# A change to a kernel

A Trainium2 kernel in Tile for eight cores. Each change is traced through the code before it is run; then its result is given, and at the end why.

## The inputs

From the reference program:

~~~python
kernel_name = 'mk_xattn_ffn_d1_seqx_r4_89651b'
~~~

The reference program's inputs, by name, type and shape, before any split over the cores:

~~~text
x: bfloat16 [4, 512, 256]
ctx_1024: bfloat16 [4, 512, 256]
L0_xattn_Wq: bfloat16 [256, 256]
L0_xattn_bq: bfloat16 [256]
L0_xattn_Wk: bfloat16 [256, 256]
L0_xattn_bk: bfloat16 [256]
L0_xattn_Wv: bfloat16 [256, 256]
L0_xattn_bv: bfloat16 [256]
L0_xattn_Wo: bfloat16 [256, 256]
L0_xattn_bo: bfloat16 [256]
L0_ffn_gate_w: bfloat16 [8, 256]
L0_ffn_gate_b: bfloat16 [8]
L0_ffn_w0: bfloat16 [8, 512, 256]
L0_ffn_b0: bfloat16 [8, 512]
L0_ffn_w1: bfloat16 [8, 512, 256]
L0_ffn_b1: bfloat16 [8, 512]
L0_ffn_w2: bfloat16 [8, 256, 512]
L0_ffn_b2: bfloat16 [8, 256]
~~~

## The kernel

This version passes the check below.

~~~python
import numpy as np
from concourse import bass, mybir
BF = mybir.dt.bfloat16
F16 = mybir.dt.float16
F32 = mybir.dt.float32
ALU = mybir.AluOpType
ACT = mybir.ActivationFunctionType
AX = mybir.AxisListType
GROUP = [list(range(8))]
def input_shard_spec():
    cores = ("core_a", "core_b", "hbm")
    batch = ("core_a", "core_b")
    return {
        "x": (batch, None, None),
        "ctx_1024": (batch, None, None),
        "L0_ffn_w0": (cores, None, None),
        "L0_ffn_w1": (cores, None, None),
        "L0_ffn_w2": (cores, None, None),
    }
def _tables():
    t = np.arange(256)
    blocks = []
    for f in (np.arange(2, 257, 2), np.arange(1, 256, 2)):
        ang = 2 * np.pi * (np.outer(t, f) % 512) / 512
        sin = np.sin(ang)
        sin[:, f == 256] = 0.0
        blocks.append((np.cos(ang), sin, np.where(f == 256, 0.5, 1.0)))
    fwd = np.stack([np.concatenate([c, s], axis=1) for c, s, _ in blocks], axis=1) / 16.0
    fwd = fwd.reshape(2, 128, 2, 256).transpose(1, 0, 2, 3)
    inv = np.stack([(m * w).T / 16.0 for i in range(2) for m, w in ((b[i], b[2]) for b in blocks)], axis=0)
    inv = inv.transpose(1, 0, 2)
    heads = (np.arange(128)[:, None] // 16 == np.arange(8)[None, :]).astype(np.float64)
    heads = np.stack([heads, -heads], axis=1)
    sgn = np.zeros((2, 128, 6, 16))
    for half in range(2):
        for blk, v in enumerate((1, 1 - 2 * half, 1, 1 - 2 * half, -1, 2 * half - 1)):
            sgn[half, :, blk] = 16.0 * v
    first = np.concatenate([fwd.reshape(128, 1024), np.eye(128), heads.reshape(128, 16)], axis=1)
    c = lambda a: np.ascontiguousarray(a).astype(np.float16)
    return c(first), c(inv), c(sgn)
def kernel(tc, ins, outs):
    nc = tc.nc
    first_np, inv_np, sgn_np = _tables()
    first_d = nc.inline_tensor(first_np, name="dft_fwd")
    inv_d = nc.inline_tensor(inv_np, name="dft_inv")
    sgn_d = nc.inline_tensor(sgn_np, name="half_sign")
    ET = mybir.EngineType
    with tc.sbuf_pool(name="sb", bufs=1) as sb, tc.sbuf_pool(name="wk", bufs=3) as wk, tc.psum_pool(
        name="ps", bufs=6
    ) as ps, tc.psum_pool(name="po", bufs=2) as po, tc.manual_schedule(
        engines={ET.PE, ET.Activation, ET.DVE, ET.SP}
    ):
        def bank(shape, dt, name):
            return ps.tile(shape, dt, name=name, tag="b")
        def copy(eng, dst, src):
            if eng is nc.scalar:
                nc.scalar.copy(dst, src)
            else:
                eng.tensor_copy(dst, src)
        x = sb.tile([128, 4, 256], BF, name="x")
        ctx = sb.tile([128, 4, 256], BF, name="ctx")
        first = sb.tile([128, 1168], F16, name="first")
        fwd = first[:, 0:1024].rearrange("p (a e c) -> p a e c", a=2, e=2)
        id16 = first[:, 1024:1152]
        heads = first[:, 1152:1168].rearrange("p (s h) -> p s h", s=2)
        inv = sb.tile([128, 4, 256], F16, name="inv")
        sgn = sb.tile([128, 6, 16], F16, name="sgn")
        xo = sb.tile([128, 2, 256], BF, name="xo")
        id32 = sb.tile([128, 128], F32, name="id32")
        idneg = sb.tile([16, 16], F16, name="idneg")
        idbf = sb.tile([128, 128], BF, name="idbf")
        wq, wk_, wv, wo = (sb.tile([128, 2, 256], BF, name="nat" + n) for n in "qkvo")
        wnat = [wq, wk_, wv, wo]
        rows = sb.tile([80, 128], BF, name="rows")
        bv = sb.tile([1, 256], BF, name="bv")
        bo = sb.tile([1, 256], BF, name="bo")
        b2 = sb.tile([8, 256], BF, name="b2")
        gbb = sb.tile([128, 8], BF, name="gbb")
        w0n = sb.tile([128, 4, 256], BF, name="w0n")
        w1n = sb.tile([128, 4, 256], BF, name="w1n")
        w2n = sb.tile([128, 2, 512], BF, name="w2n")
        def rows128(ap):
            return ap.rearrange("(a p) d -> p a d", p=128)
        nc.sync.dma_start(out=x[:], in_=rows128(ins["x"][0]))
        nc.scalar.dma_start(out=ctx[:], in_=rows128(ins["ctx_1024"][0]))
        nc.sync.dma_start(out=first[:], in_=first_d[:, :])
        for i, n in ((1, "Wk"), (0, "Wq")):
            nc.sync.dma_start(out=wnat[i][:], in_=rows128(ins["L0_xattn_" + n]))
        nc.sync.dma_start(out=w0n[:], in_=rows128(ins["L0_ffn_w0"][0]))
        nc.sync.dma_start(out=w1n[:], in_=rows128(ins["L0_ffn_w1"][0]))
        nc.sync.dma_start(out=inv[:], in_=inv_d[:, :, :])
        nc.sync.dma_start(out=wv[:], in_=rows128(ins["L0_xattn_Wv"]))
        nc.sync.dma_start(out=w2n[:], in_=rows128(ins["L0_ffn_w2"][0]))
        nc.sync.dma_start(out=rows[0:32], in_=ins["L0_ffn_b0"].rearrange("e (k p) -> (e k) p", p=128))
        nc.sync.dma_start(out=rows[32:64], in_=ins["L0_ffn_b1"].rearrange("e (k p) -> (e k) p", p=128))
        nc.sync.dma_start(out=rows[64:80], in_=ins["L0_ffn_gate_w"].rearrange("e (k p) -> (e k) p", p=128))
        nc.sync.dma_start(out=bv[:], in_=ins["L0_xattn_bv"][None, :])
        half = nc.sync.partition_id() & 1
        nc.sync.dma_start(out=sgn[:], in_=sgn_d[bass.ds(half, 1)].rearrange("o p b h -> (o p) b h"))
        nc.sync.dma_start(out=wo[:], in_=rows128(ins["L0_xattn_Wo"]))
        nc.sync.dma_start(out=xo[:], in_=rows128(ins["x"][0, bass.ds(half * 256, 256), :]))
        nc.sync.dma_start(out=bo[:], in_=ins["L0_xattn_bo"][None, :])
        nc.sync.dma_start(out=b2[:], in_=ins["L0_ffn_b2"][:, :])
        nc.sync.dma_start(out=gbb[:], in_=ins["L0_ffn_gate_b"][None, :].broadcast_to([128, 8]))
        warm = sb.tile([128, 256], F16, name="warm")
        nc.vector.memset(warm[:], 0.0)
        eps = sb.tile([128, 1], F32, name="eps")
        nc.vector.memset(eps[:], 1e-5)
        one = sb.tile([128, 1], F16, name="one")
        nc.vector.memset(one[:], 1.0)
        row1 = sb.tile([16, 128], F32, name="row1")
        nc.vector.memset(row1[:], 1.0)
        row1b = sb.tile([1, 128], BF, name="row1b")
        nc.vector.memset(row1b[:], 1.0)
        mhalf = sb.tile([128, 2], F32, name="mhalf")
        nc.gpsimd.memset(mhalf[:], -0.5)
        two = sb.tile([128, 2, 8], F32, name="two")
        nc.gpsimd.memset(two[:], 3.0e38)
        tiny = sb.tile([128, 4], F32, name="tiny")
        nc.scalar.activation(tiny[:, 0:1], eps[:], ACT.Sqrt)
        def fill(n):
            p = bank([128, 256], F32, "fill")
            for _ in range(n):
                nc.tensor.matmul(p[:], warm[:, 0:128], warm[:], start=True, stop=True)
        fill(26)
        st = sb.tile([128, 4, 6], F32, name="st")
        mv = sb.tile([128, 4, 2], F32, name="mv")
        sd = sb.tile([128, 4], F32, name="sd")
        rs = sb.tile([128, 4], F32, name="rs")
        nmr = sb.tile([128, 4], F32, name="nmr")
        ceo = sb.tile([128, 2, 2, 256], F16, name="ceo")
        xeo = sb.tile([128, 2, 2, 256], F16, name="xeo")
        xn = sb.tile([128, 4, 256], F16, name="xn")
        nc.gpsimd.tensor_copy(idbf[:], id16)
        nc.gpsimd.tensor_tensor(ceo[:, 1], ctx[:, 0:2], ctx[:, 2:4], ALU.subtract)
        nc.gpsimd.tensor_copy(id32[:], id16)
        nc.gpsimd.tensor_scalar(idneg[:], id16[0:16, 0:16], -1.0, None, ALU.mult)
        for a in range(4):
            nc.vector.bn_stats(st[:, a], x[:, a])
        nc.vector.tensor_tensor(ceo[:, 0], ctx[:, 0:2], ctx[:, 2:4], ALU.add)
        for a in range(4):
            nc.vector.bn_aggr(mv[:, a], st[:, a])
        nc.scalar.activation(sd[:], mv[:, :, 1], ACT.Sqrt, bias=eps[:])
        nc.vector.reciprocal(rs[:], sd[:])
        nc.vector.scalar_tensor_tensor(nmr[:], mv[:, :, 0], -1.0, rs[:], ALU.mult, ALU.mult)
        for a in (2, 3):
            nc.scalar.activation(xn[:, a], x[:, a], ACT.Identity, bias=nmr[:, a : a + 1], scale=rs[:, a : a + 1])
        for a in (0, 1):
            nc.vector.tensor_scalar(xn[:, a], x[:, a], mv[:, a, 0:1], rs[:, a : a + 1], ALU.subtract, ALU.mult)
        nc.vector.tensor_tensor(xeo[:, 0], xn[:, 0:2], xn[:, 2:4], ALU.add)
        nc.vector.tensor_tensor(xeo[:, 1], xn[:, 0:2], xn[:, 2:4], ALU.subtract)
        wT = [sb.tile([128, 2, 256], F16, name="wT%d" % i) for i in range(4)]
        wop = sb.tile([128, 2, 256], BF, name="wop")
        def transpose_w(i, eng):
            pt = bank([128, 2, 2, 128], BF, "pt")
            for a in range(2):
                for b in range(2):
                    src = wop[:, a] if i == 3 else wnat[i][:, a]
                    nc.tensor.transpose(pt[:, b, a], src[:, b * 128 : (b + 1) * 128], idbf[:])
            src, dst = pt[:].rearrange("p b a c -> p b (a c)"), wT[i][:]
            if i == 2:
                src, dst = src.rearrange("p b (h d) -> p b h d", d=16), dst.rearrange("p b (d h) -> p b h d", h=16)
            copy(eng, dst, src)
        xh = sb.tile([128, 2, 2, 2, 128], F16, name="xh")
        ch = sb.tile([128, 2, 2, 2, 128], F16, name="ch")
        def forward(src, dst, engs):
            for k in range(2):
                p = bank([128, 2, 256], F32, "pf")
                for eo in range(2):
                    for a in range(2):
                        nc.tensor.matmul(
                            p[:, eo],
                            src[:, eo, a, k * 128 : (k + 1) * 128],
                            fwd[:, a, eo],
                            start=(a == 0),
                            stop=(a == 1),
                        )
                copy(
                    engs[k],
                    dst[:, k].rearrange("p c e f -> p e c f"),
                    p[:].rearrange("p e (c f) -> p e c f", c=2),
                )
        q = sb.tile([128, 2, 512], F16, name="q")
        kk = sb.tile([128, 2, 512], F16, name="kk")
        v = sb.tile([128, 4, 256], F16, name="v")
        def project(i, src, dst, engs):
            for c in range(2):
                p = bank([128, 512], F32, "pq")
                for k in range(2):
                    nc.tensor.matmul(
                        p[:],
                        wT[i][:, k, c * 128 : (c + 1) * 128],
                        src[:, k].rearrange("p c e f -> p (c e f)"),
                        start=(k == 0),
                        stop=(k == 1),
                    )
                copy(engs[c], dst[:, c], p[:])
        mine = sb.tile([128, 2048], BF, name="mine")
        mine2 = sb.tile([128, 1024], BF, name="mine2")
        every = sb.tile([128, 8, 2048], BF, name="every")
        every2 = sb.tile([128, 8, 1024], BF, name="every2")
        m0 = mine[:, 0:1024].rearrange("p (k h) -> p k h", k=2)
        m1 = mine[:, 1024:2048].rearrange("p (k h) -> p k h", k=2)
        m2 = mine2[:].rearrange("p (k d) -> p k d", k=4)
        def transpose_e(src, dst, na, nb, engs):
            for b in range(nb):
                pt = bank([128, na, 128], BF, "pt")
                for a in range(na):
                    nc.tensor.transpose(pt[:, a], src[:, a, b * 128 : (b + 1) * 128], idbf[:])
                copy(engs[b], dst[:, b, :], pt[:].rearrange("p a c -> p (a c)"))
        forward(ceo, ch, (nc.scalar, nc.scalar))
        transpose_w(1, nc.scalar)
        transpose_w(0, nc.vector)
        forward(xeo, xh, (nc.vector, nc.scalar))
        project(1, ch, kk, (nc.scalar, nc.scalar))
        transpose_e(w0n, m0, 4, 2, (nc.vector, nc.scalar))
        project(0, xh, q, (nc.vector, nc.scalar))
        transpose_e(w1n, m1, 4, 2, (nc.scalar, nc.scalar))
        transpose_w(2, nc.scalar)
        fill(3)
        nc.scalar.activation(tiny[:, 1:2], sd[:, 0:1], ACT.Exp)
        z1 = sb.tile([128, 2, 512], F16, name="z1")
        z2 = sb.tile([128, 2, 512], F16, name="z2")
        pr = bank([128, 4, 16], F32, "pr")
        for c in range(2):
            nc.vector.tensor_mul(z1[:, c], q[:, c], kk[:, c])
            nc.vector.tensor_mul(z2[:, c, 0:256], q[:, c, 0:256], kk[:, c, 256:512])
            nc.vector.tensor_mul(z2[:, c, 256:512], q[:, c, 256:512], kk[:, c, 0:256])
        for c in range(2):
            hs = slice(c * 8, c * 8 + 8)
            for eo in range(2):
                co = slice(eo * 128, eo * 128 + 128)
                si = slice(256 + eo * 128, 256 + eo * 128 + 128)
                nc.tensor.matmul(pr[:, eo, hs], z1[:, c, co], heads[:, 0], start=True, stop=False)
                nc.tensor.matmul(pr[:, eo, hs], z1[:, c, si], heads[:, 0], start=False, stop=True)
                nc.tensor.matmul(pr[:, 2 + eo, hs], z2[:, c, co], heads[:, 1], start=True, stop=False)
                nc.tensor.matmul(pr[:, 2 + eo, hs], z2[:, c, si], heads[:, 0], start=False, stop=True)
        r = sb.tile([128, 4, 16], F16, name="r")
        rneg = sb.tile([128, 2, 16], F16, name="rneg")
        nc.vector.tensor_copy(r[:], pr[:])
        nc.vector.tensor_scalar(rneg[:], pr[:].rearrange("p (c e) h -> p e c h", e=2)[:, 1], -1.0, None, ALU.mult)
        pcs = [bank([16, 256], F32, "pc") for hf in range(2)]
        for hf in range(2):
            for k in range(4):
                lhs = rneg[:, k // 2] if (hf == 1 and k % 2 == 1) else r[:, k]
                nc.tensor.matmul(pcs[hf][:], lhs, inv[:, k, :], start=(k == 0), stop=(k == 3))
        m16 = sb.tile([16, 16], F32, name="m16")
        m8 = sb.tile([16, 8], F32, name="m8")
        for hf in range(2):
            nc.vector.max(m16[:, 8 * hf : 8 * hf + 8], pcs[hf][:])
        nc.vector.max(m8[:], m16[:])
        nm = sb.tile([16, 1], F32, name="nm")
        nc.vector.tensor_scalar(nm[:], m8[:, 0:1], -1.0, None, ALU.mult)
        ex = sb.tile([16, 512], F32, name="ex")
        for hf in range(2):
            nc.scalar.activation(ex[:, hf * 256 : hf * 256 + 256], pcs[hf][:], ACT.Exp, bias=nm[:])
        for g in range(2):
            p = bank([128, 2, 256], F32, "pv")
            for f in range(2):
                for k in range(2):
                    nc.tensor.matmul(p[:, f], ch[:, k, g, f], wT[2][:, k, :], start=(k == 0), stop=(k == 1))
            nc.scalar.copy(v[:, 2 * g : 2 * g + 2], p[:])
        pm = bank([128, 2], F32, "pm")
        for k in range(2):
            for a in range(2):
                nc.tensor.matmul(
                    pm[:, k : k + 1],
                    ceo[:, 0, a, k * 128 : (k + 1) * 128],
                    one[:],
                    start=(a == 0),
                    stop=(a == 1),
                )
        mctx = sb.tile([128, 2], F16, name="mctx")
        nc.scalar.mul(mctx[:], pm[:], 1.0 / 512)
        nc.gpsimd.tensor_copy(
            wop[:].rearrange("p a (d h) -> p a d h", h=16), wo[:].rearrange("p a (h d) -> p a d h", d=16)
        )
        bvp = sb.tile([1, 256], BF, name="bvp")
        nc.gpsimd.tensor_copy(bvp[:].rearrange("p (d h) -> p d h", h=16), bv[:].rearrange("p (h d) -> p d h", d=16))
        s = sb.tile([16, 512], F16, name="s")
        ssum = sb.tile([16, 2], F32, name="ssum")
        for hf in range(2):
            hs = slice(hf * 256, hf * 256 + 256)
            nc.vector.scalar_tensor_tensor(
                s[:, hs], pcs[hf][:], m8[:, 2:3], ex[:, hs], ALU.is_ge, ALU.mult, accum_out=ssum[:, hf : hf + 1]
            )
        dg = sb.tile([16, 2, 16], F32, name="dg")
        for hf in range(2):
            nc.vector.tensor_scalar(dg[:, hf], id32[0:16, 0:16], ssum[:, hf : hf + 1], None, ALU.mult)
        fill(9)
        pst = bank([128, 2, 2, 16], F32, "pst")
        for eo in range(2):
            for a in range(2):
                nc.tensor.matmul(
                    pst[:, eo, a], s[:, a * 128 : (a + 1) * 128], id16[0:16, 0:16], start=True, stop=False
                )
                nc.tensor.matmul(
                    pst[:, eo, a],
                    s[:, 256 + a * 128 : 384 + a * 128],
                    idneg[:] if eo else id16[0:16, 0:16],
                    start=False,
                    stop=True,
                )
        psum = bank([128, 16], F32, "psum")
        for hf in range(2):
            nc.tensor.matmul(psum[:], row1[:], dg[:, hf], start=(hf == 0), stop=(hf == 1))
        sT = sb.tile([128, 2, 2, 16], F16, name="sT")
        nc.vector.tensor_copy(sT[:], pst[:])
        rsum = sb.tile([128, 16], F32, name="rsum")
        nc.vector.reciprocal(rsum[:], psum[:])
        sgr = sb.tile([128, 6, 16], F32, name="sgr")
        nc.vector.tensor_mul(sgr[:], sgn[:], rsum[:, None, :].broadcast_to([128, 6, 16]))
        psf = bank([128, 4, 16], F32, "psf")
        for cs in range(2):
            for eo in range(2):
                for a in range(2):
                    nc.tensor.matmul(
                        psf[:, 2 * cs + eo],
                        fwd[:, a, eo, cs * 128 : (cs + 1) * 128],
                        sT[:, eo, a],
                        start=(a == 0),
                        stop=(a == 1),
                    )
        sf = sb.tile([128, 6, 16], F16, name="sf")
        nc.vector.tensor_mul(sf[:, 0:4], psf[:], sgr[:, 0:4])
        nc.vector.tensor_mul(sf[:, 4:6], psf[:, 2:4], sgr[:, 4:6])
        pm = bank([128, 2], F32, "pm")
        for c in range(2):
            nc.tensor.matmul(pm[:, c : c + 1], bvp[:, c * 128 : (c + 1) * 128], one[0:1, :], start=True, stop=False)
            for k in range(2):
                nc.tensor.matmul(
                    pm[:, c : c + 1],
                    wT[2][:, k, c * 128 : (c + 1) * 128],
                    mctx[:, k : k + 1],
                    start=False,
                    stop=(k == 1),
                )
        vb = sb.tile([128, 2], F32, name="vb")
        nc.scalar.copy(vb[:], pm[:])
        transpose_w(3, nc.scalar)
        transpose_e(w2n, m2, 2, 4, (nc.scalar,) * 4)
        with tc.collective(replica_groups=GROUP, shared_outs=[every[:], every2[:]], sems=2) as cc:
            ra, rb = cc.sems
            inc = cc.remote_dma_broadcast_einops(every[:], mine[:], remote_sem=ra, repeat="R p f -> S p R f")
            inc2 = cc.remote_dma_broadcast_einops(every2[:], mine2[:], remote_sem=rb, repeat="R p f -> S p R f")
            cc.wait_inc(ra, inc, acquire=[every[:]])
            cc.wait_inc(rb, inc2, acquire=[every2[:]])
        cols = sb.tile([128, 64], F32, name="cols")
        gw = sb.tile([128, 2, 8], BF, name="gw")
        pt = bank([128, 80], BF, "pt")
        nc.tensor.transpose(pt[:], rows[:], idbf[0:80, 0:80])
        nc.scalar.copy(cols[:], pt[:, 0:64])
        nc.scalar.copy(gw[:], pt[:, 64:80].rearrange("p (e k) -> p k e", k=2))
        nc.scalar.activation(tiny[0:16, 2:3], ex[:, 0:1], ACT.Silu)
        pws = [po.tile([128, 256], F32, name="pw", tag="o") for a in range(2)]
        for a in range(2):
            nc.tensor.matmul(pws[a][:], idbf[:], xo[:, a], start=True, stop=False)
            nc.tensor.matmul(pws[a][:], row1b[:], bo[:], start=False, stop=False)
        y = sb.tile([128, 4, 256], F16, name="y")
        t = sb.tile([128, 4, 256], F16, name="t")
        def dh(ap):
            return ap.rearrange("p e (d h) -> p e d h", h=16)
        def spread(ap):
            return ap[:, :, None, :].broadcast_to([128, 2, 16, 16])
        sr, si, sn = spread(sf[:, 0:2]), spread(sf[:, 2:4]), spread(sf[:, 4:6])
        vr, vi = dh(v[:, 0:2]), dh(v[:, 2:4])
        at = sb.tile([128, 2, 256], F16, name="at")
        pas = [bank([128, 256], F32, "pa") for c in range(2)]
        parts = ((y[:, 0:2], vr, sr, 0), (t[:, 0:2], vi, sn, 0), (y[:, 2:4], vi, sr, 2), (t[:, 2:4], vr, si, 2))
        for i, (dst, vv, ss, k0) in enumerate(parts):
            nc.vector.tensor_mul(dh(dst), vv, ss)
            if i == 2:
                fill(1)
            for c in range(2):
                for k in range(2):
                    nc.tensor.matmul(
                        pas[c][:],
                        dst[:, k, c * 128 : (c + 1) * 128],
                        inv[:, k0 + k, :],
                        start=(i == 0 and k == 0),
                        stop=(i == 3 and k == 1),
                    )
        nc.scalar.activation(at[:, 0], pas[0][:], ACT.Identity, bias=vb[:, 0:1])
        nc.vector.tensor_scalar(at[:, 1], pas[1][:], vb[:, 1:2], None, ALU.add)
        xm = sb.tile([128, 2, 256], F32, name="xm")
        st2 = sb.tile([128, 2, 6], F32, name="st2")
        mv2 = sb.tile([128, 2, 2], F32, name="mv2")
        ve2 = sb.tile([128, 2], F32, name="ve2")
        rs2 = sb.tile([128, 2], F32, name="rs2")
        xn2 = sb.tile([128, 2, 256], F32, name="xn2")
        xtb = sb.tile([128, 2, 256], BF, name="xtb")
        xlo = sb.tile([128, 2, 256], BF, name="xlo")
        fill(4)
        for a in range(2):
            for c in range(2):
                nc.tensor.matmul(
                    pws[a][:], at[:, c, a * 128 : (a + 1) * 128], wT[3][:, c, :], start=False, stop=(c == 1)
                )
            nc.vector.bn_stats(st2[:, a], pws[a][:])
            nc.vector.bn_aggr(mv2[:, a], st2[:, a])
            nc.vector.tensor_scalar(ve2[:, a : a + 1], mv2[:, a, 1:2], 1e-5, None, ALU.add)
            nc.gpsimd.tensor_tensor(rs2[:, a : a + 1], ve2[:, a : a + 1], mhalf[:, 0:1], ALU.pow)
        for a in range(2):
            nc.vector.tensor_scalar(xn2[:, a], pws[a][:], mv2[:, a, 0:1], rs2[:, a : a + 1], ALU.subtract, ALU.mult)
        for a in range(2):
            nc.scalar.copy(xm[:, a], pws[a][:])
        fill(16)
        pxs = [bank([128, 256], F32, "px") for k in range(2)]
        for a in range(2):
            if a == 1:
                fill(3)
            for k in range(2):
                nc.tensor.transpose(
                    pxs[k][:, a * 128 : (a + 1) * 128], xn2[:, a, k * 128 : (k + 1) * 128], id32[:]
                )
        nc.scalar.copy(xtb[:, 0], pxs[0][:])
        nc.vector.tensor_copy(xtb[:, 1], pxs[1][:])
        for k in range(2):
            nc.vector.tensor_sub(xlo[:, k], pxs[k][:], xtb[:, k])
        G = sb.tile([128, 2, 8], F32, name="G")
        acc = sb.tile([128, 2, 256], F32, name="acc")
        gT = sb.tile([8, 2, 128], F16, name="gT")
        lg = sb.tile([128, 2, 8], F32, name="lg")
        g8 = sb.tile([128, 2, 8], F32, name="g8")
        rep = sb.tile([128, 2, 8], F32, name="rep")
        sel = sb.tile([128, 2, 8], F32, name="sel")
        top = sb.tile([128, 2, 8], F32, name="top")
        dd = sb.tile([128, 2], F32, name="dd")
        th = sb.tile([128, 2], F32, name="th")
        w2g = sb.tile([128, 2], F32, name="w2g")
        def gate_logits():
            p = bank([128, 2, 8], F32, "pg")
            for a in range(2):
                for i in range(4):
                    xt = (xtb if i < 2 else xlo)[:, i % 2, a * 128 : (a + 1) * 128]
                    nc.tensor.matmul(p[:, a], xt, gw[:, i % 2, :], start=(i == 0), stop=(i == 3))
            nc.vector.tensor_add(lg[:], p[:], gbb[:, None, :].broadcast_to([128, 2, 8]))
            for a in range(2):
                nc.vector.max(g8[:, a], lg[:, a])
            nc.vector.tensor_sub(dd[:], g8[:, :, 0], g8[:, :, 1])
            nc.scalar.activation(th[:], dd[:], ACT.Tanh, scale=0.5)
        def gate_weights():
            nc.vector.tensor_copy(two[:, :, 0:2], g8[:, :, 0:2])
            for a in range(2):
                nc.vector.match_replace(rep[:, a], two[:, a], lg[:, a], -3.0e38)
            nc.vector.tensor_tensor(sel[:], rep[:], lg[:], ALU.not_equal)
            nc.vector.tensor_scalar(w2g[:], th[:], -0.5, 0.5, ALU.mult, ALU.add)
            for a in range(2):
                nc.vector.tensor_scalar(
                    top[:, a], lg[:, a], g8[:, a, 0:1], th[:, a : a + 1], ALU.is_equal, ALU.mult
                )
                nc.vector.scalar_tensor_tensor(G[:, a], top[:, a], w2g[:, a : a + 1], sel[:, a], ALU.add, ALU.mult)
        def gate_bias():
            pgt = bank([8, 2, 128], F32, "pgt")
            for a in range(2):
                nc.tensor.transpose(pgt[:, a], G[:, a], id32[:])
            nc.vector.tensor_copy(gT[:], pgt[:])
            return
        def gate_bias2():
            pb = bank([128, 2, 256], F32, "pb")
            for a in range(2):
                nc.tensor.matmul(pb[:, a], gT[:, a], b2[:], start=True, stop=True)
            nc.vector.tensor_add(acc[:], pb[:], xm[:])
        ob = sb.tile([128, 2, 256], BF, name="ob")
        acts = {}
        def hidden(e, j):
            w0T = every[:, e, 0:1024].rearrange("p (k h) -> p k h", k=2)
            w1T = every[:, e, 1024:2048].rearrange("p (k h) -> p k h", k=2)
            if j == 0:
                acts[e] = wk.tile([128, 4, 256], BF, name="act")
            hb = slice(j * 128, (j + 1) * 128)
            p1 = bank([128, 256], F32, "p1")
            for k in range(2):
                nc.tensor.matmul(p1[:], w1T[:, k, hb], xtb[:, k, :], start=(k == 0), stop=(k == 1))
            sl = wk.tile([128, 256], BF, name="sl")
            nc.scalar.activation(sl[:], p1[:], ACT.Silu, bias=cols[:, 32 + 4 * e + j : 33 + 4 * e + j])
            p0 = bank([128, 256], F32, "p0")
            for k in range(2):
                nc.tensor.matmul(p0[:], w0T[:, k, hb], xtb[:, k, :], start=(k == 0), stop=(k == 1))
            nc.vector.scalar_tensor_tensor(
                acts[e][:, j], p0[:], cols[:, 4 * e + j : 4 * e + j + 1], sl[:], ALU.add, ALU.mult
            )
        def output(e, a):
            w2T = every2[:, e].rearrange("p (k d) -> p k d", k=4)
            pf = po.tile([128, 256], F32, name="pfo", tag="o")
            for j in range(4):
                nc.tensor.matmul(
                    pf[:], acts[e][:, j, a * 128 : (a + 1) * 128], w2T[:, j, :], start=(j == 0), stop=(j == 3)
                )
            dst = ob[:, a] if e == 7 else acc[:, a]
            nc.vector.scalar_tensor_tensor(dst, pf[:], G[:, a, e : e + 1], acc[:, a], ALU.mult, ALU.add)
        hidden(0, 0)
        hidden(0, 1)
        gate_logits()
        hidden(0, 2)
        hidden(0, 3)
        hidden(1, 0)
        gate_weights()
        hidden(1, 1)
        gate_bias()
        hidden(1, 2)
        hidden(1, 3)
        gate_bias2()
        for e in range(2, 9):
            if e < 8:
                hidden(e, 0)
            if e == 2:
                output(0, 0)
                output(0, 1)
                hidden(2, 1)
            output(e - 1, 0)
            if e < 8 and e != 2:
                hidden(e, 1)
            output(e - 1, 1)
            if e < 8:
                hidden(e, 2)
                hidden(e, 3)
        res = sb.tile([128, 8, 512], BF, name="res")
        with tc.collective(replica_groups=GROUP, shared_outs=[res[:]], sems=1) as cc:
            (recv,) = cc.sems
            inc = cc.remote_dma_broadcast_einops(
                res[:], ob[:].rearrange("p a d -> p (a d)"), remote_sem=recv, repeat="R p f -> S p R f"
            )
            cc.wait_inc(recv, inc, acquire=[res[:]])
        nc.sync.dma_start(
            out=outs[0].rearrange("b (u a p) d -> p (b u) a d", a=2, p=128),
            in_=res[:].rearrange("p r (a d) -> p r a d", a=2),
        )
~~~

## The check

Each version is built for the chip and then run in the instruction-level simulator with its race detector on. The run must end, and the outputs must be finite and agree with the reference within bounds. A version can fail by a data race, a semaphore race, a deadlock, NaN or inf, wrong values, a read of memory that it has not written, or a refusal by the build. The simulator fills memory that was never written with NaN and refuses most reads of bytes that still belong to an earlier tile. Tile gives a tile its slot at its first write; tiles of one tag take their slots in the order in which the code first writes them, while other ready work may be reordered; a deadlock over slots is found when the kernel is built.

## Change 1, to the kernel above

~~~diff
--- before.py
+++ after.py
@@ -6,6 +6,7 @@
 ALU = mybir.AluOpType
 ACT = mybir.ActivationFunctionType
 AX = mybir.AxisListType
+ND = 2
 GROUP = [list(range(8))]
 def input_shard_spec():
     cores = ("core_a", "core_b", "hbm")
@@ -37,12 +38,15 @@
             sgn[half, :, blk] = 16.0 * v
     first = np.concatenate([fwd.reshape(128, 1024), np.eye(128), heads.reshape(128, 16)], axis=1)
     c = lambda a: np.ascontiguousarray(a).astype(np.float16)
-    return c(first), c(inv), c(sgn)
+    tri = np.triu(np.ones((128, 128)))
+    slots = np.broadcast_to(np.arange(1, 257)[None, :], (128, 256))
+    return c(first), c(inv), c(sgn), c(np.concatenate([tri, slots], axis=1))
 def kernel(tc, ins, outs):
     nc = tc.nc
-    first_np, inv_np, sgn_np = _tables()
+    first_np, inv_np, sgn_np, aux_np = _tables()
     first_d = nc.inline_tensor(first_np, name="dft_fwd")
     inv_d = nc.inline_tensor(inv_np, name="dft_inv")
+    aux_d = nc.inline_tensor(aux_np, name="slot_tables")
     sgn_d = nc.inline_tensor(sgn_np, name="half_sign")
     ET = mybir.EngineType
     with tc.sbuf_pool(name="sb", bufs=1) as sb, tc.sbuf_pool(name="wk", bufs=3) as wk, tc.psum_pool(
@@ -65,6 +69,8 @@
         heads = first[:, 1152:1168].rearrange("p (s h) -> p s h", s=2)
         inv = sb.tile([128, 4, 256], F16, name="inv")
         sgn = sb.tile([128, 6, 16], F16, name="sgn")
+        aux = sb.tile([128, 384], F16, name="aux")
+        tri, slots = aux[:, 0:128], aux[:, 128:384]
         xo = sb.tile([128, 2, 256], BF, name="xo")
         id32 = sb.tile([128, 128], F32, name="id32")
         idneg = sb.tile([16, 16], F16, name="idneg")
@@ -100,14 +106,16 @@
         nc.sync.dma_start(out=wo[:], in_=rows128(ins["L0_xattn_Wo"]))
         nc.sync.dma_start(out=xo[:], in_=rows128(ins["x"][0, bass.ds(half * 256, 256), :]))
         nc.sync.dma_start(out=bo[:], in_=ins["L0_xattn_bo"][None, :])
+        nc.sync.dma_start(out=aux[:], in_=aux_d[:, :])
         nc.sync.dma_start(out=b2[:], in_=ins["L0_ffn_b2"][:, :])
         nc.sync.dma_start(out=gbb[:], in_=ins["L0_ffn_gate_b"][None, :].broadcast_to([128, 8]))
         warm = sb.tile([128, 256], F16, name="warm")
         nc.vector.memset(warm[:], 0.0)
         eps = sb.tile([128, 1], F32, name="eps")
         nc.vector.memset(eps[:], 1e-5)
-        one = sb.tile([128, 1], F16, name="one")
-        nc.vector.memset(one[:], 1.0)
+        ones = sb.tile([128, 128], F16, name="ones")
+        nc.vector.memset(ones[:], 1.0)
+        one = ones[:, 0:1]
         row1 = sb.tile([16, 128], F32, name="row1")
         nc.vector.memset(row1[:], 1.0)
         row1b = sb.tile([1, 128], BF, name="row1b")
@@ -266,7 +274,7 @@
                 nc.tensor.matmul(
                     pm[:, k : k + 1],
                     ceo[:, 0, a, k * 128 : (k + 1) * 128],
-                    one[:],
+                    one,
                     start=(a == 0),
                     stop=(a == 1),
                 )
@@ -326,7 +334,7 @@
         nc.vector.tensor_mul(sf[:, 4:6], psf[:, 2:4], sgr[:, 4:6])
         pm = bank([128, 2], F32, "pm")
         for c in range(2):
-            nc.tensor.matmul(pm[:, c : c + 1], bvp[:, c * 128 : (c + 1) * 128], one[0:1, :], start=True, stop=False)
+            nc.tensor.matmul(pm[:, c : c + 1], bvp[:, c * 128 : (c + 1) * 128], ones[0:1, 0:1], start=True, stop=False)
             for k in range(2):
                 nc.tensor.matmul(
                     pm[:, c : c + 1],
@@ -418,16 +426,20 @@
         for k in range(2):
             nc.vector.tensor_sub(xlo[:, k], pxs[k][:], xtb[:, k])
         G = sb.tile([128, 2, 8], F32, name="G")
-        acc = sb.tile([128, 2, 256], F32, name="acc")
         gT = sb.tile([8, 2, 128], F16, name="gT")
         lg = sb.tile([128, 2, 8], F32, name="lg")
         g8 = sb.tile([128, 2, 8], F32, name="g8")
         rep = sb.tile([128, 2, 8], F32, name="rep")
-        sel = sb.tile([128, 2, 8], F32, name="sel")
+        sel = sb.tile([128, 2, 8], F16, name="sel")
         top = sb.tile([128, 2, 8], F32, name="top")
         dd = sb.tile([128, 2], F32, name="dd")
         th = sb.tile([128, 2], F32, name="th")
         w2g = sb.tile([128, 2], F32, name="w2g")
+        slot = sb.tile([128, 2, 8], F16, name="slot")
+        most = sb.tile([1, 1], mybir.dt.int32, name="most")
+        xnb = sb.tile([128, 2, 256], BF, name="xnb")
+        for a in range(2):
+            nc.gpsimd.tensor_copy(xnb[:, a], xn2[:, a])
         def gate_logits():
             p = bank([128, 2, 8], F32, "pg")
             for a in range(2):
@@ -437,35 +449,46 @@
             nc.vector.tensor_add(lg[:], p[:], gbb[:, None, :].broadcast_to([128, 2, 8]))
             for a in range(2):
                 nc.vector.max(g8[:, a], lg[:, a])
+            nc.vector.tensor_copy(two[:, :, 0:2], g8[:, :, 0:2])
+            for a in range(2):
+                nc.vector.match_replace(rep[:, a], two[:, a], lg[:, a], -3.0e38)
+            nc.vector.tensor_tensor(sel[:], rep[:], lg[:], ALU.not_equal)
             nc.vector.tensor_sub(dd[:], g8[:, :, 0], g8[:, :, 1])
             nc.scalar.activation(th[:], dd[:], ACT.Tanh, scale=0.5)
+        def gate_slots():
+            p = bank([128, 3, 8], F32, "pos")
+            nc.tensor.matmul(p[:, 0], tri, sel[:, 0], start=True, stop=True)
+            nc.tensor.matmul(p[:, 1], ones[:], sel[:, 0], start=True, stop=False)
+            nc.tensor.matmul(p[:, 1], tri, sel[:, 1], start=False, stop=True)
+            for a in range(2):
+                nc.tensor.matmul(p[0:1, 2], one, sel[:, a], start=(a == 0), stop=(a == 1))
+            nc.vector.tensor_mul(slot[:], p[:, 0:2], sel[:])
+            nc.vector.reduce_max(most[:], p[0:1, 2, ND:8], axis=AX.X)
         def gate_weights():
-            nc.vector.tensor_copy(two[:, :, 0:2], g8[:, :, 0:2])
-            for a in range(2):
-                nc.vector.match_replace(rep[:, a], two[:, a], lg[:, a], -3.0e38)
-            nc.vector.tensor_tensor(sel[:], rep[:], lg[:], ALU.not_equal)
             nc.vector.tensor_scalar(w2g[:], th[:], -0.5, 0.5, ALU.mult, ALU.add)
             for a in range(2):
                 nc.vector.tensor_scalar(
                     top[:, a], lg[:, a], g8[:, a, 0:1], th[:, a : a + 1], ALU.is_equal, ALU.mult
                 )
                 nc.vector.scalar_tensor_tensor(G[:, a], top[:, a], w2g[:, a : a + 1], sel[:, a], ALU.add, ALU.mult)
+        pout = []
         def gate_bias():
             pgt = bank([8, 2, 128], F32, "pgt")
             for a in range(2):
                 nc.tensor.transpose(pgt[:, a], G[:, a], id32[:])
             nc.vector.tensor_copy(gT[:], pgt[:])
-            return
         def gate_bias2():
-            pb = bank([128, 2, 256], F32, "pb")
-            for a in range(2):
-                nc.tensor.matmul(pb[:, a], gT[:, a], b2[:], start=True, stop=True)
-            nc.vector.tensor_add(acc[:], pb[:], xm[:])
+            for a in range(2):
+                pout.append(po.tile([128, 256], F32, name="pout", tag="o"))
+                nc.tensor.matmul(pout[a][:], gT[:, a], b2[:], start=True, stop=False)
         ob = sb.tile([128, 2, 256], BF, name="ob")
         acts = {}
-        def hidden(e, j):
+        def weights(e):
             w0T = every[:, e, 0:1024].rearrange("p (k h) -> p k h", k=2)
             w1T = every[:, e, 1024:2048].rearrange("p (k h) -> p k h", k=2)
+            return w0T, w1T, every2[:, e].rearrange("p (k d) -> p k d", k=4)
+        def hidden(e, j):
+            w0T, w1T, _ = weights(e)
             if j == 0:
                 acts[e] = wk.tile([128, 4, 256], BF, name="act")
             hb = slice(j * 128, (j + 1) * 128)
@@ -480,41 +503,143 @@
             nc.vector.scalar_tensor_tensor(
                 acts[e][:, j], p0[:], cols[:, 4 * e + j : 4 * e + j + 1], sl[:], ALU.add, ALU.mult
             )
+        yd = {}
         def output(e, a):
-            w2T = every2[:, e].rearrange("p (k d) -> p k d", k=4)
-            pf = po.tile([128, 256], F32, name="pfo", tag="o")
+            w2T = weights(e)[2]
+            pf = bank([128, 256], F32, "pfo")
             for j in range(4):
                 nc.tensor.matmul(
                     pf[:], acts[e][:, j, a * 128 : (a + 1) * 128], w2T[:, j, :], start=(j == 0), stop=(j == 3)
                 )
-            dst = ob[:, a] if e == 7 else acc[:, a]
-            nc.vector.scalar_tensor_tensor(dst, pf[:], G[:, a, e : e + 1], acc[:, a], ALU.mult, ALU.add)
+            yd[e, a] = wk.tile([128, 256], F16, name="yd")
+            nc.scalar.mul(yd[e, a][:], pf[:], G[:, a, e : e + 1])
+        def add_dense(e, a):
+            nc.tensor.matmul(pout[a][:], id16, yd[e, a][:], start=False, stop=False)
+        NC = 8 - ND
+        class Pack:
+            def __init__(self, first, n):
+                self.first, self.n = first, n
+                self.P = sb.tile([128, 2, NC, 128], BF, name="P%d" % first)
+                self.PG = sb.tile([128, 2, NC, 128], F16, name="PG%d" % first)
+                self.W = sb.tile([128, 2, NC, 128], F16, name="W%d" % first)
+                self.xe = sb.tile([128, 2, NC, 128], BF, name="xe%d" % first)
+                self.acts, self.ye = {}, {}
+            def select(self):
+                sl = slots[:, self.first : self.first + 128]
+                for a in range(2):
+                    nc.vector.tensor_tensor(
+                        self.P[:, a],
+                        sl[:, None, :].broadcast_to([128, NC, 128]),
+                        slot[:, a, ND:8, None].broadcast_to([128, NC, 128]),
+                        ALU.is_equal,
+                    )
+            def weigh(self, eng):
+                for a in range(2):
+                    eng.tensor_tensor(
+                        self.PG[:, a], self.P[:, a], G[:, a, ND:8, None].broadcast_to([128, NC, 128]), ALU.mult
+                    )
+            def gather(self, h, engs):
+                es = slice(h * (NC // 2), (h + 1) * (NC // 2))
+                for k in range(2):
+                    p = bank([128, NC // 2, 128], F32, "px2")
+                    for a in range(2):
+                        nc.tensor.matmul(
+                            p[:], xnb[:, a, k * 128 : (k + 1) * 128], self.P[:, a, es], start=(a == 0), stop=(a == 1)
+                        )
+                    copy(engs[k], self.xe[:, k, es], p[:])
+            def transposes(self, a, eng):
+                p = bank([128, NC, 128], F16, "pW")
+                for i in range(NC):
+                    nc.tensor.transpose(p[:, i], self.PG[:, a, i], id16)
+                copy(eng, self.W[:, a], p[:])
+            def hidden(self, i):
+                e = ND + i
+                w0T, w1T, _ = weights(e)
+                p1 = bank([128, 4, 128], F32, "p1c")
+                p0 = bank([128, 4, 128], F32, "p0c")
+                act = self.acts[i] = wk.tile([128, 4, 128], BF, name="actc%d" % self.first)
+                sl = wk.tile([128, 4, 128], BF, name="slc%d" % self.first)
+                for w, p in ((w1T, p1), (w0T, p0)):
+                    for j in range(4):
+                        hb = slice(j * 128, (j + 1) * 128)
+                        for k in range(2):
+                            nc.tensor.matmul(p[:, j], w[:, k, hb], self.xe[:, k, i], start=(k == 0), stop=(k == 1))
+                        if p is p1:
+                            nc.scalar.activation(
+                                sl[:, j], p1[:, j], ACT.Silu, bias=cols[:, 32 + 4 * e + j : 33 + 4 * e + j]
+                            )
+                        else:
+                            nc.vector.scalar_tensor_tensor(
+                                act[:, j], p0[:, j], cols[:, 4 * e + j : 4 * e + j + 1], sl[:, j], ALU.add, ALU.mult
+                            )
+            def output(self, i, eng):
+                w2T = weights(ND + i)[2]
+                p = bank([128, 256], F32, "py")
+                for j in range(4):
+                    nc.tensor.matmul(p[:], self.acts[i][:, j], w2T[:, j, :], start=(j == 0), stop=(j == 3))
+                self.ye[i] = wk.tile([128, 256], F16, name="ye%d" % self.first)
+                copy(eng, self.ye[i][:], p[:])
+            def put_back(self, i, dst, start, stop):
+                for a in range(2):
+                    nc.tensor.matmul(dst[a][:], self.W[:, a, i], self.ye[i][:], start=start, stop=stop)
+        main = Pack(0, 128)
         hidden(0, 0)
         hidden(0, 1)
         gate_logits()
         hidden(0, 2)
+        gate_slots()
+        main.select()
         hidden(0, 3)
+        gate_weights()
+        main.weigh(nc.gpsimd)
         hidden(1, 0)
-        gate_weights()
         hidden(1, 1)
-        gate_bias()
+        main.gather(0, (nc.scalar, nc.vector))
         hidden(1, 2)
         hidden(1, 3)
+        output(0, 0)
+        output(0, 1)
+        gate_bias()
+        output(1, 0)
+        output(1, 1)
         gate_bias2()
-        for e in range(2, 9):
-            if e < 8:
-                hidden(e, 0)
-            if e == 2:
-                output(0, 0)
-                output(0, 1)
-                hidden(2, 1)
-            output(e - 1, 0)
-            if e < 8 and e != 2:
-                hidden(e, 1)
-            output(e - 1, 1)
-            if e < 8:
-                hidden(e, 2)
-                hidden(e, 3)
+        for e in range(ND):
+            for a in range(2):
+                add_dense(e, a)
+        main.hidden(0)
+        main.gather(1, (nc.scalar, nc.vector))
+        main.transposes(0, nc.scalar)
+        main.transposes(1, nc.vector)
+        main.hidden(1)
+        main.output(0, nc.scalar)
+        main.hidden(2)
+        main.output(1, nc.vector)
+        main.put_back(0, pout, False, False)
+        count = nc.values_load(most[:], engines=[ET.PE, ET.Activation, ET.DVE], min_val=0, max_val=256)
+        with tc.If(count > 128):
+            more = Pack(128, 128)
+            more.select()
+            more.weigh(nc.vector)
+            for h in range(2):
+                more.gather(h, (nc.scalar, nc.vector))
+            more.transposes(0, nc.scalar)
+            more.transposes(1, nc.vector)
+            for i in range(NC):
+                more.hidden(i)
+                more.output(i, nc.scalar)
+                pm = [bank([128, 256], F32, "pmore") for a in range(2)]
+                more.put_back(i, pm, True, True)
+                for a in range(2):
+                    nc.vector.tensor_add(xm[:, a], xm[:, a], pm[a][:])
+        for i in range(3, NC):
+            main.hidden(i)
+            main.output(i - 1, nc.vector if i % 2 else nc.scalar)
+            main.put_back(i - 2, pout, False, False)
+        main.output(NC - 1, nc.scalar)
+        main.put_back(NC - 2, pout, False, False)
+        main.put_back(NC - 1, pout, False, True)
+        for a in range(2):
+            nc.vector.tensor_add(ob[:, a], pout[a][:], xm[:, a])
         res = sb.tile([128, 8, 512], BF, name="res")
         with tc.collective(replica_groups=GROUP, shared_outs=[res[:]], sems=1) as cc:
             (recv,) = cc.sems
~~~

### Trace

1. The diff, in order.
   - `ND = 2` is added. `_tables` returns a fourth table: `tri` (128x128) beside `slots` (1 to 256), float16.
   - `aux` [128,384] is allocated and loaded on SP before `b2`.
   - `one` becomes a view of `ones` [128,128]; two matmul operands are renamed.
   - `acc` goes, `sel` becomes F16, and `slot`, `most` (int32) and `xnb` (GpSimd copies of `xn2`) are added.
   - The top-2 selection moves into `gate_logits`. `gate_slots` takes one bank of tag "b".
   - `gate_bias2` opens two `pout` tiles under tag "o".
   - `output` scales into `yd` (pool `wk`), and `add_dense` adds it into `pout`.
   - `Pack` gathers tokens per expert, runs the FFN and puts results back. A second `Pack` sits under `tc.If(count > 128)`.
   - `ob` becomes `pout` plus `xm`.

2. Slot numbering. `tri` is upper triangular, so lhsT.T @ `sel` gives at row m the sum over k <= m, an inclusive count. For a=1, `ones` with `sel[:, 0]` adds the first half's total. Then `slot = p * sel` is 0 for an unselected token and 1 to 256 otherwise, exact in F16. `slots` starts at 1, so 0 matches nothing. `Pack(0)` compares with 1..128 and `Pack(128)` with 129..256. No token is lost or counted twice.

3. Does `start=True` in the "pos" bank destroy a partial sum? The Trainium skill's PSUM page says `first_mm` clears the written-bits of the whole bank over the written quadrants, not the data. Here `p[:, 0]` is complete before `p[:, 1]` opens, and `p[:, 1]` is complete before `p[0:1, 2]` opens. Only one group is open at a time. The same test covers `p1c[:, j]`, closed at k=1 before the next j.

4. `pout`: can its long accumulation be cleared by others? Each PSUM tile of tag "o" is padded to one bank, and `pout[0]` and `pout[1]` are the third and fourth tiles of tag "o" with two slots. The earlier two, `pws`, are last read by `bn_stats`, the `xn2` scaling and the `xm` copies, all earlier in code. The only start is `gT` @ `b2`. Four `add_dense` and twelve main put-back matmuls use start=False; only the last pair has stop=True. Inside the If, `put_back(i, pm, True, True)` aims at tag "b" banks, so the group survives.

5. `yd` has three slots but four tiles: (0,0), (0,1), (1,0), (1,1). Does the fourth write wait on something that waits on it? ScalarE's `mul` into `yd[1, 1]` needs `yd[0, 0]` released, that is, `add_dense(0, 0)` on PE. PE's path there is the matmuls of `output(1, 1)`, `gate_bias2`, then `add_dense(0, 0)`. `gate_bias2` needs `gT`, a VectorE copy listed before `output(1, 0)`, and the `pws` slots, already readable as free. `add_dense(0, 0)` needs `yd[0, 0]`, earlier on ScalarE. None needs `yd[1, 1]`. PE runs past the stalled ScalarE and frees the slot: no cycle, although the release comes later in the code than the write.

6. Other `wk` rings. `ye0`, three slots: `output(3)` at i=4 takes the slot of `ye[0]`, read by `put_back(0)` before the If. `output(4)` at i=5 takes that of `ye[1]`, read by `put_back(1)` at i=3. `output(5)` takes that of `ye[2]`, read at i=4. `actc0`: `hidden(3)` takes the slot of `acts[0]`, read by `output(0)`. `hidden(5)` takes that of `acts[2]`, read by `output(2)` at i=3. All releases precede. In the If, each i finishes before the next.

7. "b" banks, six. Largest tiles: `p1c` 4x128x4 = 2048 bytes, "px2" 3x128x4 = 1536, "pW" 6x128x2 = 1536; each fits one bank. Every bank is drained by a ScalarE or VectorE read issued right after its matmuls, so a seventh first write waits only on earlier work. In `hidden`, PE writes column j+1 of the bank while ScalarE reads column j; the PSUM page makes that a collision if concurrent, but Tile orders same-bank pairs within one tensor.

8. Operands. `tri`, `ones` and `sel` are all F16; `xnb` and `P` BF; `W` and `ye` F16. `P` and `PG` come from SBUF inputs starting at partition 0; GpSimd's `weigh` touches no PSUM. Each VectorE op takes at most one PSUM input (`p0` with `sl`, `pm` with `xm`, `pout` with `xm`). The new PE transposes are F16 to F16 with even runs. `scalar.mul` takes a [128,1] column of `G`, as ScalarE allows for scale. `most` is a 4-byte maximum, not a sum.

9. First reads of new data. `aux` is loaded whole. `slot`, columns 2 to 7 used, is written whole. `P` precedes `gather(0)`, which fills `xe` 0..2 before `hidden(0)`; `gather(1)` fills 3..5 before `hidden(3)`. `PG` is written by GpSimd before the transposes, and `W` before `put_back(0)`. `G` is written in `gate_weights` before `weigh` and `output`.

10. Values. An empty slot gathers zeros, and its FFN gives a finite bias result, multiplied by a zero row of `W`. Dense experts 0 and 1 carry `G` through `yd`; experts 2 to 7 carry it through `PG`. The bias and the residual `xm` are each added once. F16 rounding of the outputs is small.

11. The If. `count` is loaded on PE, ScalarE and VectorE, exactly the engines its body uses. Its `xm` updates are VectorE writes that the final `ob` add, also VectorE, reads; Tile tracks that pair. If skipped, `xm` keeps its `pws` copy. Added SBUF is about 42 KiB (two packs 24 KiB, rings about 16, the rest about 2), beside well under 150 KiB.

12. Weighing. No fault was traced. The riskiest new access is the fourth `yd` write with three slots; `add_dense(0, 0)` on PE, independent of that write, closes it. Second is the register-driven If, whose engine list matches its body. The forecast is a pass, with some doubt over the builder's treatment of these two.

Verdict before the run: it passes the check (chance of passing: 70 in 100).

### Result

The version passed the check.

## Why change 1 passed

A near version deadlocked:

~~~text
concourse.bass_interp.DeadlockException: Deadlock detected!
Tile actc_941 (needed by I-898, BassTileConditionalBlock from kernel.py::619) is waiting for a slot of tag 'actc' (without tag= or offset=, a tile's tag is its name) of pool 'wk' (bufs=3); only 1 of that tag's slots is held (by actc_851), but this control-flow block can't start until as many are free as its body uses.
If the tiles on a line above must be live at the same time, raise bufs= for their tag or give some of them another tag.
Core 0, ins I-1189, InstMatmult from kernel.py::566 deadlocked waiting for instruction I-898, BassTileConditionalBlock from kernel.py::619 to start in instruction I-1189
[cut]
~~~

From that version to this one:

~~~diff
--- before.py
+++ after.py
@@ -558,6 +558,6 @@
                 p1 = bank([128, 4, 128], F32, "p1c")
                 p0 = bank([128, 4, 128], F32, "p0c")
-                act = self.acts[i] = wk.tile([128, 4, 128], BF, name="actc")
-                sl = wk.tile([128, 4, 128], BF, name="slc")
+                act = self.acts[i] = wk.tile([128, 4, 128], BF, name="actc%d" % self.first)
+                sl = wk.tile([128, 4, 128], BF, name="slc%d" % self.first)
                 for w, p in ((w1T, p1), (w0T, p0)):
                     for j in range(4):
@@ -578,5 +578,5 @@
                 for j in range(4):
                     nc.tensor.matmul(p[:], self.acts[i][:, j], w2T[:, j, :], start=(j == 0), stop=(j == 3))
-                self.ye[i] = wk.tile([128, 256], F16, name="ye")
+                self.ye[i] = wk.tile([128, 256], F16, name="ye%d" % self.first)
                 copy(eng, self.ye[i][:], p[:])
             def put_back(self, i, dst, start, stop):
~~~

The easiest place to break is the `If` body. Per the message, a control-flow block "can't start until as many are free as its body uses", counted per tag. The body runs `more.hidden(i)` six times, so it uses all three `actc` slots.

In the near version both packs shared the name `actc`, hence one tag. Before the block, `main.hidden(0)` to `main.hidden(2)` write three tiles; `main.output(0)` and `main.output(1)` release two. The third, `main.acts[2]`, is read by `main.output(2)`, at i = 3 after the block. The message shows this: one slot is held, by `actc_851` (likely `main.acts[2]`), the block I-898 waits for it, and PE matmul I-1189 waits for I-898. Its holder's reader stands behind the block, so neither moves.

`name="actc%d" % self.first` gives the packs the tags `actc0` and `actc128`, so the body counts only its own. `ye%d` does the same for `main.ye[1]`, read by `main.put_back(1)` only after the block; the message does not name `ye`. `slc` held nothing across it, since `main.hidden(2)` reads its own `sl`. No tile of tag "b" crosses the block: the last ones written before it are those of `main.hidden(2)` and `main.output(1)`, and both functions read them.

On a chip. No chip run of this version is shown, and a pass in the simulator leaves that open.

The trace in hindsight. No step tested the rule that decided the run. Step 6 came nearest, with its `actc0` ring, yet covered the body only with "In the If, each i finishes before the next", which says nothing of slots free at the block's start; step 11 checked the engines, `xm` and the SBUF total, not slots.

Step 7 is false in "Every bank is drained by a ScalarE or VectorE read": the `fill` banks of tag "b" have no reader.

The pass settles the `yd` ring of step 5 and the build's acceptance of the `If`. Whether the arm with count above 128 ran is not shown.

To carry over. When a Tile `If` is placed between a tile's write and its last read, check for each tag the body uses that enough slots are free without releases that come after the block; in one pool, without `tag=` or `offset=`, a name shared by both sides makes one tag.
